# A change to a kernel

A Trainium2 kernel in raw Bass. Each change is traced through the code before it is run; then its result is given, and at the end why.

## The inputs

From the reference program:

~~~python
kernel_name = 'mk_adj_ffn_d1_adj_r2_70d53b'
~~~

The reference program's inputs, by name, type and shape:

~~~text
x: float32 [16, 512, 128]
adj: float32 [16, 512, 512]
L0_gnn_w_se: float32 [3, 128]
L0_gnn_b_se: float32 [3]
L0_gnn_conv1_w: float32 [128, 128, 1]
L0_gnn_bn1_g: float32 [128]
L0_gnn_bn1_b: float32 [128]
L0_gnn_bn1_m: float32 [128]
L0_gnn_bn1_v: float32 [128]
L0_gnn_conv2_w: float32 [128, 128, 17]
L0_gnn_bn2_g: float32 [128]
L0_gnn_bn2_b: float32 [128]
L0_gnn_bn2_m: float32 [128]
L0_gnn_bn2_v: float32 [128]
L0_gnn_w_msg: float32 [128, 128]
L0_gnn_b_msg: float32 [128]
L0_gnn_w_ih: float32 [384, 256]
L0_gnn_b_ih: float32 [384]
L0_gnn_w_hh: float32 [384, 128]
L0_gnn_b_hh: float32 [384]
L0_ffn_gamma: float32 [128]
L0_ffn_beta: float32 [128]
L0_ffn_Wr: float32 [128, 8]
L0_ffn_br: float32 [8]
L0_ffn_W1: float32 [8, 128, 256]
L0_ffn_b1: float32 [8, 256]
L0_ffn_W2: float32 [8, 256, 128]
L0_ffn_b2: float32 [8, 128]
~~~

## The kernel

This version passes the check below. Parts that the changes do not touch are left out, as marked.

~~~python
from contextlib import ExitStack
import numpy as np
import concourse.bass as bass
from concourse import mybir
F32 = mybir.dt.float32
F32R = mybir.dt.float32r
U32 = mybir.dt.uint32
I32 = mybir.dt.int32
ALU = mybir.AluOpType
ACT = mybir.ActivationFunctionType
AX = mybir.AxisListType
P = 128
# ... lines 13 to 16 left out
TAPS = 17
# ... lines 18 to 20 left out
EXPERTS = 8
HALVES = 2
TOP = 2
EPS = 1e-5
TILE = 256
TT = TILE // P
SLOTS = 4
FIRST = 4
RING = 2 * SLOTS
# ... lines 30 to 41 left out
R_W = P
# ... lines 43 to 45 left out
CONV_A = 3
# ... lines 47 to 54 left out
W2 = W1 + 16
BLOCKS = W2 + 16
WCOLS = BLOCKS * P
HALF = NODES // 2
PADDED = NODES + 2 * PAD
(V_G1, V_G2, V_V1, V_V2, V_B1, V_B2, V_M1, V_M2, V_IH, V_HH, V_GAMMA, V_BETA, V_SE, V_EB1, V_BR, V_BM,
 V_WR, V_EB2) = (0, 1, 2, 3, 4, 5, 6, 7, 8, 11, 14, 15, 16, 17, 33, 33 + EXPERTS, 34 + EXPERTS, 34 + 2 * EXPERTS)
VCOLS = V_EB2 + EXPERTS
# ... lines 63 to 72 left out
C_STEP = C_TID + NT
C_TRI8 = C_STEP + LAST
# ... lines 75 to 81 stand in the diff
DENSE_BUFFERS = 3
ROOT_STEPS = 3
# ... lines 84 to 114 left out
def gnn_moe(nc, x, adj_t, weights, vectors, consts, pads, routed, w_all, out):
# ... lines 116 to 118 left out
    with ExitStack() as ctx:
        def sb(name, shape, dt=F32):
            return ctx.enter_context(nc.sbuf_tensor(name, shape, dt))
        def bank(name):
            return ctx.enter_context(nc.psum_tensor(name, [P, 512], F32))
        def sem(name):
            return ctx.enter_context(nc.semaphore(name))
        with ExitStack() as early:
            def once(name, shape, dt=F32):
                return early.enter_context(nc.sbuf_tensor(name, shape, dt))
# ... lines 129 to 134 stand in the diff
        w_t = [sb(f"w_t{i}", [P, XCOLS], F32R) for i in range(RING)]
        yT = [sb(f"yT{i}", [P, TILE]) for i in range(2)]
        y_t = [sb(f"y_t{i}", [P, TT, P]) for i in range(RING)]
# ... lines 138 to 149 stand in the diff
        vec = sb("vec", [P, VCOLS])
        dv = sb("dv", [P, 10])
        cst = sb("cst", [P, CCOLS])
# ... lines 153 to 240 left out
        G0, G1, G2, H0, H1, Y, C2, M = (bank(n) for n in ("G0", "G1", "G2", "H0", "H1", "Y", "C2", "M"))
        DIST = (G2, G1, G0, M)
        LOGITS, RANKS, COUNTS = C2[:, 0:32], C2[:, 32:64], C2[:, 64:64 + EXPERTS]
        XT, HID, YO = (H1, G2), (H0, G0), (Y, G1)
        w_loaded, w_hi_done, w_lo_done = (
            {name: sem(f"{what}_{name}") for name in parts} for what in ("w_loaded", "w_hi", "w_lo"))
        vec_loaded, cst_loaded = sem("vec_loaded"), sem("cst_loaded")
# ... lines 248 to 255 stand in the diff
            sem, ("x_ln_loaded", "x_res_loaded", "adj_loaded", "out_set", "rows_out"))
        pe_xnT, pe_xT, pe_conv1, pe_s, pe_msg, pe_router, pe_dist, pe_rank, pe_conv2, pe_msgT = map(
            sem, ("pe_xnT", "pe_xT", "pe_conv1", "pe_s", "pe_msg", "pe_router", "pe_dist", "pe_rank",
                  "pe_conv2", "pe_msgT"))
        pe_conv_s = sem("pe_conv_s")
        pe_nmp, pe_r, pe_z, pe_hn, pe_n, pe_outT = map(sem, ("pe_nmp", "pe_r", "pe_z", "pe_hn", "pe_n", "pe_outT"))
        xnT_f32, xlT_f32, h1_f32, s_f32, msg_f32, msg_done, gap_tanh, uv_hi, exp_done = map(
            sem, ("xnT_f32", "xlT_f32", "h1_f32", "s_f32", "msg_f32", "msg_done", "gap_tanh", "uv_hi", "exp_done"))
        both_f32, xc_hi, nmp_hi, r_tanh, z_tanh, gh_f32, n_tanh = map(
            sem, ("both_f32", "xc_hi", "nmp_hi", "r_tanh", "z_tanh", "gh_f32", "n_tanh"))
        ln1_step, xl_ready, ln2_step, nb_done, xn_ready, x1_ready, rstd = map(
            sem, ("ln1_step", "xl_ready", "ln2_step", "nb_done", "xn_ready", "x1_ready", "rstd"))
        xlT_hi, xlT_split, odd_hi, odd_split = map(sem, ("xlT_hi", "xlT_split", "odd_hi", "odd_split"))
        rt_step, uv_split, a_prod, xc_pre, xc_split = map(
            sem, ("rt_step", "uv_split", "a_prod", "xc_pre", "xc_split"))
# ... lines 271 to 276 stand in the diff
        w_in = [sem(f"w_in{i}") for i in range(RING)]
        pe_xtT, xT_hi, xT_split, pe_h, gelu_done, pe_y, yT_done, pe_yT, own_step, own_done, y_done, added = map(
            sem, ("pe_xtT", "xT_hi", "xT_split", "pe_h", "gelu_done", "pe_y", "yT_done", "pe_yT", "own_step",
                  "own_done", "y_done", "added"))
# ... lines 281 to 284 left out
        def is_graph(g, n):
            return isinstance(g, int) and g == n
        def flat(tile):
            return tile[:, :, :].rearrange("p t d -> p (t d)")
        def tile_of(g, j):
            n = SLOTS * (g - FIRST) + j
            return n, n % RING, 16 * (n // RING + 1)
# ... lines 292 to 295 left out
        def last_items():
# ... lines 297 to 299 left out
            while n < STREAMED + LAST or k < len(dense):
                if n < STREAMED + LAST:
                    yield m, n, n % RING, 16 * (n // RING + 1)
                    m, n = m + 1, n + 1
                if n > STREAMED + SPACED or n == STREAMED + LAST:
                    for entry in dense[k:k + 1 + n % 2]:
# ... lines 306 to 311 stand in the diff
        def is_tile(item):
            return len(item) == 4
        def last_of_load(k):
            return max(item[0] for item in items if not is_tile(item) and item[4] == k)
# ... lines 316 to 324 left out
        def _(sp):
            def load(name):
                first, blocks, raw = parts[name]
                sp.dma_start(raw, weights[:, first * P:(first + blocks) * P]).then_inc(w_loaded[name], 16)
            sp.dma_start(x_ln[:], x_v[0]).then_inc(x_ln_loaded, 16)
            sp.dma_start(vec[:], vectors).then_inc(vec_loaded, 16)
            sp.dma_start(cst[:], consts).then_inc(cst_loaded, 16)
            for name in ("first", "conv_a", "conv_b"):
                load(name)
            sp.dma_start(adj[:], adj_v[0]).then_inc(adj_loaded, 16)
            load("gates")
# ... lines 336 to 343 stand in the diff
                sp.dma_start(xt[j][:], routed[bass.ds(at, TILE), :].rearrange("(t p) c -> p t c", p=P)).then_inc(
                    xt_in[j], 16)
                sp.dma_start(w_t[j][:].bitcast(F32), w_all[bass.ds(e, 1), :, :].rearrange("e p h -> p (e h)")).then_inc(
# ... lines 347 to 351 left out
            def dense_loads(k):
                if k >= DENSE_BUFFERS:
                    sp.wait_ge(pe_y, last_of_load(k - DENSE_BUFFERS) + 1)
                    sp.wait_ge(yT_done, last_of_load(k - DENSE_BUFFERS) + 1)
                e = DENSE_LOADS[k][0]
                sp.dma_start(wd[k % DENSE_BUFFERS][:].bitcast(F32), w_all[e, :, :]).then_inc(
                    wd_in[k % DENSE_BUFFERS], 16)
            def iteration(g, tail, more, moe):
                d = g - 1
                def next_loads(j):
                    n, slot, loads = tile_of(g + 1, j)
# ... lines 363 to 371 stand in the diff
                        sp.dma_start(out_v[d], x1[:]).then_inc(out_set, 16)
# ... lines 373 to 377 left out
                    sp.dma_start(x_ln[:], x_v[g + 2]).then_inc(x_ln_loaded, 16)
# ... lines 379 to 384 stand in the diff
                if FIRST - 1 <= g < GRAPHS - 1:
# ... lines 386 to 396 left out
            for e in range(EXPERTS):
                at = sp.value_load(t_pad[0:1, e:e + 1], min_val=e * REGION, max_val=e * REGION + TOKENS)
                sp.dma_start(routed[bass.ds(at, TILE), :], pads[0:TILE, :]).then_inc(pads_stored, 16)
# ... lines 400 to 421 left out
        def _(pe):
# ... lines 423 to 427 left out
            def transposes(psum, tile):
                for t in range(NT):
                    last = pe.transpose(psum[:, t * P:(t + 1) * P], tile[:, t * P:(t + 1) * P], ident)
                return last
            def row_transposes(psum, tile, blocks):
                for t in range(blocks):
                    last = pe.transpose(psum[:, t * P:(t + 1) * P], tile[:, t, 0:P], ident)
                return last
            def conv_sum(a, b):
                for i in range(a, b):
                    w = CONV_S + i if i < TAPS_B else CONV_A + i
                    last = product(C2[:, 0:HALF], w, cv_h[:, 2, i:i + HALF], cv_l[:, 2, i:i + HALF],
# ... lines 440 to 442 left out
            def conv_diff(a, b):
                for k in range(a, b):
                    h, i = divmod(k, TAPS_A)
                    last = product(C2[:, h * HALF:(h + 1) * HALF], CONV_A + k, cv_h[:, h, i:i + HALF],
                                   cv_l[:, h, i:i + HALF], start=(i == 0), stop=(k in (TAPS_A - 1, TAPS - 1)))
                if b == TAPS:
                    last.then_inc(pe_conv2, 1)
# ... lines 450 to 456 left out
            def hidden_products(psum, w, x_h, x_l):
                for h in range(HALVES):
# ... lines 459 to 461 left out
                    last = pe.matmul(half, w[:, (2 + h) * P:(3 + h) * P], x_h, start=False, stop=True)
                last.then_inc(pe_h, 1)
            def hidden(n, j, loads, m=None):
                m = n if m is None else m
                pe.wait_ge(xT_split, n + 1)
                pe.wait_ge(w_in[j], loads)
                if m > 0:
                    pe.wait_ge(gelu_done, m if m <= STREAMED else m - 1)
                hidden_products(HID[bank_set(m)], w_t[j], xT_h[n % 2][:], xT_l[n % 2][:])
            def dense_hidden(m, q, e, u, k):
                pe.wait_ge(xd_split, q + 1)
                pe.wait_ge(wd_in[k % DENSE_BUFFERS], 16 * (k // DENSE_BUFFERS + 1))
                pe.wait_ge(gelu_done, m - 1)
# ... lines 475 to 486 stand in the diff
                for t in range(TT):
                    last = pe.transpose(YO[bank_set(m)][:, TILE + t * P:TILE + (t + 1) * P],
                                        yT[m % 2][:, t * P:(t + 1) * P], ident)
                last.then_inc(pe_yT, 1)
            def first(g):
# ... lines 492 to 502 left out
            def iteration(g, tail, more, moe):
# ... lines 504 to 511 left out
                def tile_b(j):
                    if moe:
                        second(tile_of(g, j)[0], w_t[tile_of(g, j)[1]])
                if is_graph(g, 1):
                    pe.wait_ge(w1_loaded, 16)
                    for n in range(16):
# ... lines 518 to 523 stand in the diff
                    pe.wait_ge(w_lo_done["conv_a"], 1)
                pe.wait_ge(odd_split, g + 1)
                if tail:
# ... lines 527 to 536 left out
                if is_graph(g, 0):
                    pe.wait_ge(w_lo_done["conv_b"], 1)
                pe.wait_ge(both_f32, g + 1)
                pe.wait_ge(diff_split, g + 1)
# ... lines 541 to 548 stand in the diff
                if tail:
                    pe.wait_ge(x1_ready, d + 1)
                dist(2)
# ... lines 552 to 560 stand in the diff
                    row_transposes(G0, row, NT).then_inc(pe_xnT, 1)
                if is_graph(g, 0):
# ... lines 563 to 573 left out
                if tail:
                    pe.wait_ge(xnT_f32, d + 1)
                    pe.wait_ge(xc_pre, g + 1)
                    for t in range(NT):
                        last = pe.matmul(LOGITS[:, t * EXPERTS:(t + 1) * EXPERTS], xnT[:, t * P:(t + 1) * P], wr_g[:],
# ... lines 579 to 581 left out
                for j in range(NT):
                    pe.wait_ge(a_prod, NT * g + j + 1)
                    last = pe.matmul(G0[:], msg_t[:, j, :], ex[:, j, :], start=(j == 0), stop=(j == NT - 1))
# ... lines 585 to 616 left out
            pe.wait_ge(w_lo_done["first"], 1)
            first(0)
            head(0)
            run(iteration)
            g = GRAPHS - 1
            back(STREAMED - 1)
# ... lines 623 to 638 stand in the diff
                if 0 <= i - 1:
                    back(items[i - 1][0])
# ... lines 641 to 646 left out
                if i == AT_ROUTE:
                    pe.wait_ge(xnT_f32, g + 1)
                    for t in range(NT):
                        last = pe.matmul(M[:, t * EXPERTS:(t + 1) * EXPERTS], xnT[:, t * P:(t + 1) * P], wr_g[:],
                                         start=True, stop=True)
                    last.then_inc(pe_router, 1)
        @block.scalar
        def _(act):
            def w_hi_part(name):
                first, blocks, raw = parts[name]
# ... lines 657 to 660 left out
                nc.scalar.copy(w_hi[:, first * P:(first + blocks) * P], raw).then_inc(w_hi_done[name], 1)
            def turned(n, s=0, before=None):
                act.wait_ge(pe_xtT, n + 1)
                if n >= 2:
                    act.wait_ge(pe_h, n - 1 if before is None else before + 1)
                nc.scalar.copy(xT_h[n % 2][:], XT[s][:, 0:TILE]).then_inc(xT_hi, 1)
# ... lines 667 to 677 stand in the diff
                    act.wait_ge(pe_yT, m - 1)
                nc.scalar.activation(yT[m % 2][:], YO[bank_set(m)][:, 0:TILE], ACT.Identity,
                                     bias=w[:, X_B2:X_B2 + 1].bitcast(F32)).then_inc(yT_done, 1)
            def normalized_rows(d):
# ... lines 682 to 686 left out
                for t in range(NT):
                    last = nc.scalar.activation(row[:, t, 0:P], x1_of(d)[:, t, :], ACT.Identity, scale=rs[:, t:t + 1],
                                                bias=nb[:, t:t + 1])
                last.then_inc(xn_ready, 1)
# ... lines 691 to 693 left out
            def turned_hi(graph):
                act.wait_ge(pe_xT, graph + 1)
                nc.scalar.copy(xlT_h[:], M[:]).then_inc(xlT_hi, 1)
            def first(g):
# ... lines 698 to 702 left out
            def iteration(g, tail, more, moe):
                d = g - 1
                def tile_turned(j):
                    if (moe and (j < SLOTS or more)) or (g == FIRST - 1 and j == SLOTS):
                        turned(tile_of(g, j)[0])
                def tile_gelu(j):
                    if moe:
# ... lines 710 to 715 stand in the diff
                        results(n, w_t[n % RING])
                act.wait_ge(pe_s, g + 1)
                nc.scalar.activation(s_f[0:64, :], G2[0:64, :], ACT.Identity, bias=vec[0:64, V_SE:V_SE + 1])
                nc.scalar.activation(s_f[64:P, :], G2[64:P, :], ACT.Square,
                                     bias=vec[64:P, V_SE:V_SE + 1]).then_inc(s_f32, 1)
# ... lines 721 to 724 left out
                nc.scalar.copy(v_s[96:P, :], s_f[96:P, :]).then_inc(uv_hi, 1)
# ... lines 726 to 728 left out
                nc.scalar.activation(msg_f, G1[:], ACT.Relu, bias=vec[:, V_BM:V_BM + 1]).then_inc(msg_f32, 1)
# ... lines 730 to 732 left out
                nc.scalar.copy(xlT[:], M[:]).then_inc(xlT_f32, 1)
# ... lines 734 to 742 left out
                nc.scalar.copy(flat(msg_t), M[:]).then_inc(msg_done, 1)
                for j in range(NT):
                    act.wait_ge(pe_dist, NT * g + j + 1)
                    nc.scalar.activation(ex[:, j, :], DIST[j][:], ACT.Exp, scale=2.0).then_inc(exp_done, 1)
                if is_graph(g, 0):
# ... lines 748 to 753 stand in the diff
                    normalized_rows(d)
                tile_results(1)
                if tail:
                    act.wait_ge(pe_xnT, d + 1)
                    nc.scalar.copy(xnT[:], G0[:]).then_inc(xnT_f32, 1)
# ... lines 759 to 783 left out
                nc.scalar.activation(nn[:], tr[:], ACT.Tanh, bias=vec[:, V_IH + 2:V_IH + 3]).then_inc(n_tanh, 1)
# ... lines 785 to 790 left out
            act.wait_ge(dv_step, 6)
            first(0)
# ... lines 793 to 807 stand in the diff
                if i >= 0:
                    item = items[i]
                    results(item[0], w_t[item[2]] if is_tile(item) else wd[item[4] % DENSE_BUFFERS])
                if i == AT_SUM + 2:
                    normalized_rows(d)
                if i == AT_NORM:
                    act.wait_ge(pe_xnT, d + 1)
                    act.wait_ge(xd_split, DENSE - 1)
                    nc.scalar.copy(xnT[:], C2[:]).then_inc(xnT_f32, 1)
# ... lines 817 to 819 left out
        def _(pool):
            def w_lo_part(name):
                first, blocks, raw = parts[name]
# ... lines 823 to 896 left out
        def _(dve):
            def w_lo_part(name):
                first, blocks, raw = parts[name]
# ... lines 900 to 911 left out
            def over(ap, axis, shape):
                return ap.unsqueeze(axis).broadcast_to(shape)
            def carry_wait():
                nc.vector.memset(spare[:], 0.0)
            def statistics(src, which, step, g, scale, bias):
                for t in range(NT):
                    last = nc.vector.bn_stats(st[:, which, t, :], src[:, t, :])
# ... lines 919 to 921 left out
                for t in range(NT):
                    last = nc.vector.bn_aggr(mv[:, which, t, :], st[:, which, t, :])
# ... lines 924 to 927 left out
            def roots(g, a, b):
                first = (2 + 3 * ROOT_STEPS) * g
# ... lines 930 to 957 left out
            def normalize_x(graph):
                if graph == 0:
                    dve.wait_ge(rstd, 1)
                for t in range(NT):
                    last = nc.vector.tensor_scalar(xl[:, t, :], x_ln[:, t, :], mv[:, 1, t, 0:1],
                                                   rs[:, NT + t:NT + t + 1], ALU.subtract, ALU.mult)
                last.then_inc(xl_ready, 1)
            def split_lo(graph):
                dve.wait_ge(xlT_hi, graph + 1)
                nc.vector.tensor_tensor(xlT_l[:], M[:], xlT_h[:].bitcast(F32), ALU.subtract).then_inc(xlT_split, 1)
            def router_steps(d):
# ... lines 969 to 974 left out
                def choose(logits=LOGITS):
                    dve.wait_ge(pe_router, d + 1)
                    step(nc.vector.tensor_tensor(lg[:], logits.rearrange("p (t e) -> p t e", t=NT),
                                                 over(br_b[:], 1, [P, NT, EXPERTS]), ALU.add))
                    carry_wait()
                    for t in range(NT):
                        last = nc.vector.max(top[:, t, :], lg[:, t, :])
# ... lines 982 to 987 stand in the diff
                    step(nc.vector.tensor_copy(pick[:], top_i[:, :, 0:2]))
                    hots = hot[:, :, :, :].rearrange("p t k e -> p (t k) e")
                    picks = pick[:, :, :].rearrange("p t k -> p (t k)")
                    step(nc.vector.tensor_tensor(hots, over(cst[:, C_IOTA:C_IOTA + EXPERTS], 1, [P, NT * 2, EXPERTS]),
                                                 over(picks, 2, [P, NT * 2, EXPERTS]), ALU.is_equal))
# ... lines 993 to 1010 left out
                def place():
# ... lines 1012 to 1025 left out
                    step(nc.vector.tensor_tensor(hot_w[:], hot[:], over(RANKS.rearrange("p (t e) -> p t e", t=NT), 2,
                                                                        [P, NT, 2, EXPERTS]), ALU.mult))
                    step(nc.vector.tensor_reduce(at_f[:].rearrange("p t k -> p (t k)"),
# ... lines 1029 to 1035 stand in the diff
                done = [0]
                every = tiles == LAST
                def step(instruction, wait=True, beside=None):
                    done[0] += 1
                    instruction.then_inc(tab_step, 1)
                    if wait:
                        if beside:
                            next(beside, None)
                        dve.wait_ge(tab_step, first + done[0])
                def count():
                    step(nc.vector.tensor_scalar(t_c[:], COUNTS[0:1, :], float(TILE - 1) if every else 0.0, None,
                                                 ALU.add), wait=False)
                def tables(beside):
                    done[0] = 1
                    dve.wait_ge(tab_step, first + 1)
# ... lines 1051 to 1093 left out
                stack(v_s, s_f, C_DV, 96, P).then_inc(uv_split, 1)
            def tile_lo(n, s=0):
# ... lines 1096 to 1101 stand in the diff
                nc.vector.tensor_tensor(pick_w[n % 4][:], xt[j][:, :, R_W:R_W + EXPERTS],
                                        over(w_t[j][:, X_OH:X_OH + EXPERTS].bitcast(F32), 1, [P, TT, EXPERTS]),
                                        ALU.mult).then_inc(own_step, 1)
                dve.wait_ge(own_step, n + 1)
                nc.vector.tensor_reduce(own_w[n % 4][:], pick_w[n % 4][:], AX.X, ALU.add).then_inc(own_done, 1)
            def take_places(n, j, loads):
                dve.wait_ge(xt_in[j], loads)
                nc.vector.tensor_copy(ids[:, n - STREAMED, :], xt[j][:, :, R_ID].bitcast(U32))
            def weigh(n, m=None):
                m = n if m is None else m
                y = y_t[n % RING][:] if n < STREAMED else y_last[n - STREAMED]
                dve.wait_ge(pe_yT, m + 1)
                dve.wait_ge(own_done, n + 1)
                nc.vector.tensor_tensor(y, YO[bank_set(m)][:, TILE:2 * TILE].rearrange("p (t d) -> p t d", t=TT),
                                        over(own_w[n % 4][:], 2, [P, TT, P]), ALU.mult).then_inc(y_done, 1)
            def dense_weigh(m, q, e, u, k, before):
                if before is None:
                    dve.wait_ge(xn_ready, ROUTED + q + 1)
                    dve.wait_ge(rt_step, router_first(ROUTED + q + 1))
                else:
                    dve.wait_ge(y_done, before + 1)
                dve.wait_ge(pe_yT, m + 1)
                for i in range(TT):
                    t = u * TT + i
                    last = nc.vector.scalar_tensor_tensor(
                        out=x1_d[q][:, t, :], in0=YO[bank_set(m)][:, TILE + i * P:TILE + (i + 1) * P],
                        scalar=w_d[q][:, t, e:e + 1], in1=x1_d[q][:, t, :], op0=ALU.mult, op1=ALU.add)
                last.then_inc(y_done, 1)
            def dense_split(q):
# ... lines 1131 to 1133 left out
                nc.vector.tensor_tensor(xd_l[q][:], xnT[:], xd_h[q][:].bitcast(F32), ALU.subtract).then_inc(xd_split, 1)
# ... lines 1135 to 1145 left out
            def shift(d):
                nc.vector.scalar_tensor_tensor(out=nb[:], in0=mv[:, 0, :, 0], scalar=-1.0, in1=rs[:, 0:NT],
                                               op0=ALU.mult, op1=ALU.mult).then_inc(nb_done, 1)
            def first(g):
                dve.wait_ge(h1_f32, g + 1)
                split(h1[:, 1:PADDED:2], cv_h[:, 2, :], cv_l[:, 2, :], odd_hi, odd_split, g)
            def differences(g):
                nc.vector.tensor_tensor(diff[:, 0, :], h1[:, 0:PADDED:2], h1[:, 1:PADDED:2], ALU.subtract)
                nc.vector.tensor_tensor(diff[:, 1, :], h1[:, 2:PADDED + 2:2], h1[:, 1:PADDED:2],
                                    ALU.subtract).then_inc(diff_f32, 1)
                dve.wait_ge(diff_f32, g + 1)
                split(diff[:], cv_h[:, 0:2, :], cv_l[:, 0:2, :], diff_hi, diff_split, g)
# ... lines 1158 to 1185 stand in the diff
                def tile_weigh(j):
# ... lines 1187 to 1192 stand in the diff
                    residual_sum(d, G0)
                tile_own(0)
# ... lines 1195 to 1205 left out
                    normalize_x(g + 1)
                dve.wait_ge(adj_loaded, 16 * g + 16)
# ... lines 1208 to 1213 stand in the diff
                dve.wait_ge(xlT_f32, g + 1)
                if tail:
# ... lines 1216 to 1219 left out
                dve.wait_ge(pe_conv2, g + 1)
                dve.wait_ge(xc_base, g + 1)
# ... lines 1222 to 1227 stand in the diff
                nc.vector.scalar_tensor_tensor(out=xc_l[:], in0=xc[:], scalar=0.0, in1=xc_h[:].bitcast(F32),
# ... lines 1229 to 1234 stand in the diff
                if more and not is_graph(g, GRAPHS - 2):
                    statistics_x(g + 2)
                dve.wait_ge(nmp_hi, g + 1)
                nc.vector.tensor_tensor(nm_l, G0[:], nm_h.bitcast(F32), ALU.subtract).then_inc(nmp_split, 1)
# ... lines 1239 to 1246 left out
                nc.vector.scalar_tensor_tensor(out=tr[:], in0=tr[:], scalar=1.0, in1=gh[:], op0=ALU.add,
                                               op1=ALU.mult).then_inc(gate_step, 1)
# ... lines 1249 to 1251 left out
                nc.vector.scalar_tensor_tensor(out=gr[:], in0=tz[:], scalar=1.0, in1=xlT[:], op0=ALU.add,
                                               op1=ALU.mult).then_inc(gru_step, 1)
                if more:
                    first(g + 1)
# ... lines 1256 to 1261 stand in the diff
                dve.wait_ge(n_tanh, g + 1)
                nc.vector.scalar_tensor_tensor(out=tz[:], in0=tz[:], scalar=-1.0, in1=nn[:], op0=ALU.add,
                                               op1=ALU.mult).then_inc(gru_step, 1)
                dve.wait_ge(gru_step, 3 * g + 2)
                nc.vector.tensor_tensor(gr[:], gr[:], tz[:], ALU.subtract).then_inc(gru_step, 1)
# ... lines 1267 to 1313 left out
            nc.vector.tensor_copy(pre[:, NT, :], cst[:, C_START:C_START + EXPERTS])
            dve.wait_ge(pe_br, 1)
            nc.vector.tensor_tensor(br_b[:], H0[:, 16:16 + EXPERTS], vec[:, V_BR:V_BR + EXPERTS],
                                    ALU.add).then_inc(br_set, 1)
# ... lines 1318 to 1332 stand in the diff
                        weigh(item[1], item[0])
                    else:
                        half = (item[1], item[3])
                        dense_weigh(*item, sums.get(half))
# ... lines 1337 to 1342 left out
                if i == AT_NORM + 1:
# ... lines 1344 to 1349 stand in the diff
    import concourse.bacc as bacc
    from concourse.bass_utils import run_bass_kernel_spmd
    a = {k: np.asarray(v) for k, v in inputs.items()}
    g = {k.removeprefix("L0_gnn_"): v for k, v in a.items()}
# ... lines 1354 to 1402 left out
    w_all = nc.dram_tensor("w_all", (EXPERTS, P, XCOLS), F32, kind="Internal").ap()
# ... lines 1404 to 1407 left out
~~~

## The check

Each version is built for the chip and then run in the instruction-level simulator with its race detector on. The run must end, and the outputs must be finite and agree with the reference within bounds. A version can fail by a data race, a semaphore race, a deadlock, NaN or inf, wrong values, a read of memory that it has not written, or a refusal by the build. The simulator fills memory that was never written with NaN and refuses most reads of bytes that still belong to an earlier tile.

## Change 1, to the kernel above

~~~diff
--- before.py
+++ after.py
@@ -75,7 +75,8 @@
 C_OH = C_TRI8 + EXPERTS * EXPERTS
 CCOLS = C_OH + EXPERTS * EXPERTS
 X_W2 = 4 * P
-X_B1 = X_W2 + 2 * P
+X_W2_LO = X_W2 + 2 * P
+X_B1 = X_W2_LO + 2 * P
 X_B2 = X_B1 + HALVES
 X_OH = X_B2 + 1
 XCOLS = X_B1 + 16
@@ -129,6 +130,7 @@
             w_raw = once("w_raw", [P, (3 + TAPS + TAPS_B) * P])
             gates_raw = once("gates_raw", [P, 9 * P])
             w1_raw = once("w1_raw", [P, 16 * P])
+            w2_raw = once("w2_raw", [P, 16 * P])
             w_s = once("w_s", [P, EXPERTS, XCOLS], F32R)
             beta_b = once("beta_b", [P, P])
         xt = [sb(f"xt{i}", [P, TT, ROW]) for i in range(RING)]
@@ -138,12 +140,13 @@
         xT_h = [sb(f"xT_h{i}", [P, TILE], F32R) for i in range(2)]
         xT_l = [sb(f"xT_l{i}", [P, TILE], F32R) for i in range(2)]
         ge = [sb(f"ge{i}", [P, HALVES, TILE]) for i in range(2)]
+        ge_h = [sb(f"ge_h{i}", [P, HALVES, TILE], F32R) for i in range(2)]
+        ge_l = [sb(f"ge_l{i}", [P, HALVES, TILE], F32R) for i in range(2)]
         pick_w = [sb(f"pick_w{i}", [P, TT, EXPERTS]) for i in range(4)]
         own_w = [sb(f"own_w{i}", [P, TT]) for i in range(4)]
         wd = [sb(f"wd{i}", [P, XCOLS], F32R) for i in range(DENSE_BUFFERS)]
         xd_h = [sb(f"xd_h{i}", [P, NODES], F32R) for i in range(DENSE)]
         xd_l = [sb(f"xd_l{i}", [P, NODES], F32R) for i in range(DENSE)]
-        late_end = sb("late_end", [P, 512])
         pool_spare = sb("pool_spare", [P, LAST])
         w_hi = sb("w_hi", [P, SPLIT_BLOCKS * P], F32R)
         w_lo = sb("w_lo", [P, SPLIT_BLOCKS * P], F32R)
@@ -248,8 +251,8 @@
         conv_summed = sem("conv_summed")
         zeroed, rows_set = sem("zeroed"), sem("rows_set")
         dv_step, dv_pow = sem("dv_step"), sem("dv_pow")
-        w1_loaded, w2_loaded, w1_hi, w12_ready, w12_stored = map(
-            sem, ("w1_loaded", "w2_loaded", "w1_hi", "w12_ready", "w12_stored"))
+        w1_loaded, w2_loaded, w1_hi, w2_hi, w12_ready, w12_stored = map(
+            sem, ("w1_loaded", "w2_loaded", "w1_hi", "w2_hi", "w12_ready", "w12_stored"))
         beta_set, pe_br, br_set, pe_b1, b1_set = map(sem, ("beta_set", "pe_br", "br_set", "pe_b1", "b1_set"))
         pads_stored = sem("pads_stored")
         x_ln_loaded, x_res_loaded, adj_loaded, out_set, rows_out = map(
@@ -271,6 +274,7 @@
         diff_f32, diff_hi, diff_split = map(sem, ("diff_f32", "diff_hi", "diff_split"))
         nmp_split, gate_step, gru_step, xc_base = map(sem, ("nmp_split", "gate_step", "gru_step", "xc_base"))
         root_step = sem("root_step")
+        ge_hi, ge_dense_hi, ge_split = map(sem, ("ge_hi", "ge_dense_hi", "ge_split"))
         tab_step, xd_hi, xd_split = map(sem, ("tab_step", "xd_hi", "xd_split"))
         wd_in = [sem(f"wd_in{i}") for i in range(DENSE_BUFFERS)]
         xt_in = [sem(f"xt_in{i}") for i in range(RING)]
@@ -306,6 +310,7 @@
                         yield m, *entry
                         m, k = m + 1, k + 1
         items = list(last_items())
+        dense_number = {item[0]: i for i, item in enumerate(item for item in items if len(item) != 4)}
         number = {item[1]: item[0] for item in items if len(item) == 4}
         def bank_set(m):
             return 0 if m < STREAMED else m % 2
@@ -336,8 +341,7 @@
             sp.wait_ge(xl_ready, 1)
             sp.dma_start(x_ln[:], x_v[1]).then_inc(x_ln_loaded, 16)
             sp.dma_start(w1_raw[:], weights[:, W1 * P:(W1 + 16) * P]).then_inc(w1_loaded, 16)
-            sp.dma_start(w_s[:, :, X_W2:X_W2 + 2 * P].bitcast(F32),
-                         weights[:, W2 * P:(W2 + 16) * P].rearrange("p (e h) -> p e h", e=EXPERTS)).then_inc(w2_loaded, 16)
+            sp.dma_start(w2_raw[:], weights[:, W2 * P:(W2 + 16) * P]).then_inc(w2_loaded, 16)
             sp.dma_start(routed[DUMMY:DUMMY + TAKEN, :], pads[0:TAKEN, :]).then_inc(pads_stored, 16)
             sp.dma_start(out[TOKENS:TOKENS + TAKEN, :], pads[0:TAKEN, 0:P]).then_inc(out_set, 16)
             def tile_loads(j, at, e):
@@ -363,9 +367,6 @@
                     if n >= RING:
                         sp.wait_ge(added, 16 * TT * (n - RING + 1))
                     tile_loads(slot, *chosen[j])
-                if g == 1:
-                    sp.wait_ge(w12_ready, 2)
-                    sp.dma_start(w_all.rearrange("e p h -> p e h"), w_s[:].bitcast(F32)).then_inc(w12_stored, 16)
                 if tail:
                     sp.wait_ge(x1_ready, d + 1)
                     if d < ROUTED:
@@ -379,6 +380,9 @@
                 if FIRST - 1 <= g < GRAPHS - 1:
                     sp.wait_ge(tab_step, TAB_STEPS * (g - 2))
                 sp.dma_start(x_res[:], x_v[g]).then_inc(x_res_loaded, 16)
+                if g == 2:
+                    sp.wait_ge(w12_ready, 3)
+                    sp.dma_start(w_all.rearrange("e p h -> p e h"), w_s[:].bitcast(F32)).then_inc(w12_stored, 16)
                 if g == FIRST - 1:
                     sp.wait_ge(w12_stored, 16)
                     sp.wait_ge(pads_stored, 16)
@@ -475,12 +479,15 @@
                 cols = slice(u * TILE, (u + 1) * TILE)
                 hidden_products(HID[bank_set(m)], wd[k % DENSE_BUFFERS], xd_h[q][:, cols], xd_l[q][:, cols])
             def second(m, w):
-                pe.wait_ge(gelu_done, m + 1)
+                pe.wait_ge(ge_split, m + 1)
                 if m > 0:
                     pe.wait_ge(y_done, m if m <= STREAMED else m - 1)
+                y = YO[bank_set(m)][:, 0:TILE]
                 for h in range(HALVES):
-                    last = pe.matmul(YO[bank_set(m)][:, 0:TILE], w[:, X_W2 + h * P:X_W2 + (h + 1) * P].bitcast(F32),
-                                     ge[m % 2][:, h, :], start=(h == 0), stop=(h == HALVES - 1))
+                    w_hs, w_ls = (w[:, first + h * P:first + (h + 1) * P] for first in (X_W2, X_W2_LO))
+                    pe.matmul(y, w_hs, ge_h[m % 2][:, h, :], start=(h == 0), stop=False)
+                    pe.matmul(y, w_hs, ge_l[m % 2][:, h, :], start=False, stop=False)
+                    last = pe.matmul(y, w_ls, ge_h[m % 2][:, h, :], start=False, stop=(h == HALVES - 1))
                 last.then_inc(pe_y, 1)
             def back(m):
                 pe.wait_ge(yT_done, m + 1)
@@ -518,6 +525,8 @@
                         last = pe.matmul(H0[:, n:n + 1], w1_raw[:, n * P:(n + 1) * P], vec[:, V_BETA:V_BETA + 1],
                                          start=True, stop=True)
                     last.then_inc(pe_b1, 1)
+                if is_graph(g, FIRST):
+                    pe.wait_ge(b1_set, 1)
                 tile_a(0)
                 if is_graph(g, 0):
                     pe.wait_ge(w_lo_done["conv_s"], 1)
@@ -541,8 +550,6 @@
                 conv_diff(0, 4)
                 if is_graph(g, 0):
                     pe.wait_ge(rows_set, 1)
-                if is_graph(g, 1):
-                    pe.wait_ge(b1_set, 1)
                 pe.wait_ge(uv_split, g + 1)
                 dist(0)
                 dist(1)
@@ -552,9 +559,8 @@
                 pe.wait_ge(msg_done, g + 1)
                 dist(3)
                 tile_a(1)
-                conv_diff(4, 14)
+                conv_diff(4, TAPS)
                 tile_b(1)
-                conv_diff(14, TAPS)
                 if tail:
                     pe.wait_ge(xn_ready, d + 1)
                     pe.wait_ge(exp_done, NT * g + 3)
@@ -623,16 +629,16 @@
             pe.wait_ge(nmp_split, GRAPHS)
             pe.wait_ge(r_tanh, GRAPHS)
             pe.wait_ge(z_tanh, GRAPHS)
-            for i in range(-2, len(items) + 1):
-                if i + 2 < len(items) and is_tile(items[i + 2]):
-                    m, n, j, loads = items[i + 2]
+            for i in range(-3, len(items) + 1):
+                if i + 3 < len(items) and is_tile(items[i + 3]):
+                    m, n, j, loads = items[i + 3]
                     turn(n, j, loads, bank_set(m), 1 + (n > STREAMED))
-                if 0 <= i + 1 < len(items):
-                    if is_tile(items[i + 1]):
-                        m, n, j, loads = items[i + 1]
+                if 0 <= i + 2 < len(items):
+                    if is_tile(items[i + 2]):
+                        m, n, j, loads = items[i + 2]
                         hidden(n, j, loads, m)
                     else:
-                        dense_hidden(*items[i + 1])
+                        dense_hidden(*items[i + 2])
                 if 0 <= i < len(items):
                     item = items[i]
                     second(item[0], w_t[item[2]] if is_tile(item) else wd[item[4] % DENSE_BUFFERS])
@@ -667,11 +673,17 @@
             def gelu(m, w):
                 act.wait_ge(pe_h, m + 1)
                 if m >= 2:
-                    act.wait_ge(pe_y, m - 1)
+                    act.wait_ge(ge_split, m - 1)
                 for h in range(HALVES):
                     last = nc.scalar.activation(ge[m % 2][:, h, :], HID[bank_set(m)][:, h * TILE:(h + 1) * TILE], ACT.Gelu,
                                                 bias=w[:, X_B1 + h:X_B1 + h + 1].bitcast(F32))
                 last.then_inc(gelu_done, 1)
+            def hidden_hi(n, m=None):
+                m = n if m is None else m
+                act.wait_ge(gelu_done, m + 1)
+                if m >= 2:
+                    act.wait_ge(pe_y, m - 1)
+                nc.scalar.copy(ge_h[m % 2][:], ge[m % 2][:]).then_inc(ge_hi, 1)
             def results(m, w):
                 act.wait_ge(pe_y, m + 1)
                 if m >= 2:
@@ -710,6 +722,7 @@
                         n, slot, loads = tile_of(g, j)
                         act.wait_ge(w_in[slot], loads)
                         gelu(n, w_t[slot])
+                        hidden_hi(n)
                 def tile_results(j):
                     n = tile_of(g, 0)[0] + j
                     if moe and n >= 0:
@@ -748,6 +761,10 @@
                     act.wait_ge(w1_loaded, 16)
                     nc.scalar.activation(w_s[:, :, 0:2 * P], w1_raw[:].rearrange("p (e h) -> p e h", e=EXPERTS),
                                          ACT.Copy, scale=vec[:, V_GAMMA:V_GAMMA + 1]).then_inc(w1_hi, 1)
+                if is_graph(g, 1):
+                    act.wait_ge(w2_loaded, 16)
+                    nc.scalar.copy(w_s[:, :, X_W2:X_W2 + 2 * P],
+                                   w2_raw[:].rearrange("p (e h) -> p e h", e=EXPERTS)).then_inc(w2_hi, 1)
                 tile_gelu(1)
                 tile_turned(2)
                 if tail:
@@ -793,15 +810,16 @@
             run(iteration)
             d = GRAPHS - 1
             results(STREAMED - 1, w_t[(STREAMED - 1) % RING])
-            for i in range(-2, len(items)):
-                if i + 2 < len(items) and is_tile(items[i + 2]):
-                    m, n, j, loads = items[i + 2]
+            for i in range(-3, len(items)):
+                if i + 3 < len(items) and is_tile(items[i + 3]):
+                    m, n, j, loads = items[i + 3]
                     turned(n, bank_set(m), number[n - 2] if n - 2 in number else n - 2)
-                if i + 1 >= 0 and i + 1 < len(items):
-                    item = items[i + 1]
+                if 0 <= i + 2 < len(items):
+                    item = items[i + 2]
                     if is_tile(item):
                         act.wait_ge(w_in[item[2]], item[3])
                         gelu(item[0], w_t[item[2]])
+                        hidden_hi(item[1], item[0])
                     else:
                         act.wait_ge(wd_in[item[4] % DENSE_BUFFERS], 16 * (item[4] // DENSE_BUFFERS + 1))
                         gelu(item[0], wd[item[4] % DENSE_BUFFERS])
@@ -982,6 +1000,7 @@
                     step(last)
                     step(nc.vector.tensor_tensor(gap[:], top[:, :, 0], top[:, :, 1], ALU.subtract), wait=False)
                     assert done[0] == ROUTER_GAP
+                def take_two():
                     for t in range(NT):
                         last = nc.vector.max_index(top_i[:, t, :], top[:, t, :], lg[:, t, :])
                     step(last)
@@ -1029,7 +1048,7 @@
                                                  hot_w[:, :, :, :].rearrange("p t k e -> p (t k) e"), AX.X, ALU.add))
                     step(nc.vector.tensor_copy(at_u[:], at_f[:].rearrange("p t k -> p (t k)")), wait=False)
                     assert done[0] == ROUTER_STEPS
-                return choose, place
+                return choose, take_two, place
             def table_steps(d, tiles, table):
                 start, expert = t_start[table], t_expert[table]
                 first = TAB_STEPS * (d - 1)
@@ -1096,6 +1115,15 @@
                 dve.wait_ge(xT_hi, n + 1)
                 nc.vector.tensor_tensor(xT_l[n % 2][:], XT[s][:, 0:TILE], xT_h[n % 2][:].bitcast(F32),
                                         ALU.subtract).then_inc(xT_split, 1)
+            def hidden_lo(m, hi_done, count):
+                dve.wait_ge(hi_done, count)
+                nc.vector.tensor_tensor(ge_l[m % 2][:], ge[m % 2][:], ge_h[m % 2][:].bitcast(F32),
+                                        ALU.subtract).then_inc(ge_split, 1)
+            def dense_hidden_split(m):
+                dve.wait_ge(gelu_done, m + 1)
+                dve.wait_ge(pe_y, m - 1)
+                nc.vector.tensor_copy(ge_h[m % 2][:], ge[m % 2][:]).then_inc(ge_dense_hi, 1)
+                hidden_lo(m, ge_dense_hi, dense_number[m] + 1)
             def own_weight(n, j, loads):
                 dve.wait_ge(w_in[j], loads)
                 dve.wait_ge(xt_in[j], loads)
@@ -1158,28 +1186,37 @@
             def iteration(g, tail, more, moe):
                 d = g - 1
                 if tail:
-                    choose, place = router_steps(d)
+                    choose, take_two, place = router_steps(d)
                     if 0 < d < ROUTED:
                         count = table_of(d)[0]
-                if is_graph(g, 1):
-                    dve.wait_ge(w1_hi, 1)
-                    nc.vector.scalar_tensor_tensor(
-                        out=w_s[:, :, 2 * P:4 * P], in0=w1_raw[:].rearrange("p (e h) -> p e h", e=EXPERTS),
-                        scalar=vec[:, V_GAMMA:V_GAMMA + 1], in1=w_s[:, :, 0:2 * P].bitcast(F32), op0=ALU.mult,
-                        op1=ALU.subtract).then_inc(w12_ready, 1)
-                    dve.wait_ge(w2_loaded, 16)
-                    dve.wait_ge(pe_b1, 1)
-                    nc.vector.tensor_tensor(w_s[:, :, X_B1:X_B1 + HALVES].bitcast(F32),
-                                            H0[:, 0:16].rearrange("p (e h) -> p e h", h=HALVES),
-                                            vec[:, V_EB1:V_EB1 + 16].rearrange("p (e h) -> p e h", h=HALVES),
-                                            ALU.add).then_inc(b1_set, 1)
-                    nc.vector.tensor_copy(w_s[:, :, X_B2].bitcast(F32), vec[:, V_EB2:V_EB2 + EXPERTS])
-                    nc.vector.tensor_copy(w_s[:, :, X_OH:X_OH + EXPERTS].bitcast(F32),
-                                          cst[:, C_OH:C_OH + 64].rearrange("p (e f) -> p e f", f=EXPERTS))
-                    nc.vector.memset(w_s[:, :, X_OH + EXPERTS:].bitcast(F32), 0.0).then_inc(w12_ready, 1)
+                def expert_weights():
+                    if is_graph(g, 1):
+                        dve.wait_ge(w1_hi, 1)
+                        nc.vector.scalar_tensor_tensor(
+                            out=w_s[:, :, 2 * P:4 * P], in0=w1_raw[:].rearrange("p (e h) -> p e h", e=EXPERTS),
+                            scalar=vec[:, V_GAMMA:V_GAMMA + 1], in1=w_s[:, :, 0:2 * P].bitcast(F32), op0=ALU.mult,
+                            op1=ALU.subtract).then_inc(w12_ready, 1)
+                        dve.wait_ge(pe_b1, 1)
+                        nc.vector.tensor_tensor(w_s[:, :, X_B1:X_B1 + HALVES].bitcast(F32),
+                                                H0[:, 0:16].rearrange("p (e h) -> p e h", h=HALVES),
+                                                vec[:, V_EB1:V_EB1 + 16].rearrange("p (e h) -> p e h", h=HALVES),
+                                                ALU.add).then_inc(b1_set, 1)
+                        nc.vector.tensor_copy(w_s[:, :, X_B2].bitcast(F32), vec[:, V_EB2:V_EB2 + EXPERTS])
+                        nc.vector.tensor_copy(w_s[:, :, X_OH:X_OH + EXPERTS].bitcast(F32),
+                                              cst[:, C_OH:C_OH + 64].rearrange("p (e f) -> p e f", f=EXPERTS))
+                        nc.vector.memset(w_s[:, :, X_OH + EXPERTS:].bitcast(F32), 0.0).then_inc(w12_ready, 1)
+                    if is_graph(g, 2):
+                        dve.wait_ge(w2_hi, 1)
+                        nc.vector.tensor_tensor(
+                            w_s[:, :, X_W2_LO:X_W2_LO + 2 * P], w2_raw[:].rearrange("p (e h) -> p e h", e=EXPERTS),
+                            w_s[:, :, X_W2:X_W2 + 2 * P].bitcast(F32), ALU.subtract).then_inc(w12_ready, 1)
                 def tile_split(j):
                     if (moe and (j < SLOTS or more)) or (g == FIRST - 1 and j == SLOTS):
                         tile_lo(tile_of(g, j)[0])
+                def tile_hidden(j):
+                    if moe:
+                        n = tile_of(g, j)[0]
+                        hidden_lo(n, ge_hi, n + 1)
                 def tile_own(j):
                     if moe:
                         own_weight(*tile_of(g, j))
@@ -1187,6 +1224,7 @@
                     n = tile_of(g, 0)[0] + j
                     if moe and n >= 0:
                         weigh(n)
+                tile_hidden(0)
                 tile_split(1)
                 operands_lo(g)
                 if tail:
@@ -1208,6 +1246,8 @@
                 for j in range(NT):
                     dve.wait_ge(exp_done, NT * g + j + 1)
                     nc.vector.tensor_tensor(ex[:, j, :], ex[:, j, :], adj[:, j, :], ALU.mult).then_inc(a_prod, 1)
+                    if j == 0:
+                        tile_hidden(1)
                 tile_split(2)
                 tile_own(1)
                 dve.wait_ge(both_f32, g + 1)
@@ -1222,6 +1262,7 @@
                 nc.vector.scalar_tensor_tensor(out=pairs, in0=C2[:].rearrange("p (h m) -> p m h", h=2),
                                                scalar=dv[:, D_SC2:D_SC2 + 1], in1=pairs, op0=ALU.mult,
                                                op1=ALU.add).then_inc(xc_pre, 1)
+                expert_weights()
                 if more:
                     split_lo(g + 1)
                 dve.wait_ge(xc_hi, g + 1)
@@ -1229,6 +1270,9 @@
                                                op0=ALU.max, op1=ALU.subtract).then_inc(xc_split, 1)
                 if tail:
                     choose()
+                tile_hidden(2)
+                if tail:
+                    take_two()
                     if d >= ROUTED:
                         dense_split(d - ROUTED)
                 tile_weigh(1)
@@ -1256,6 +1300,7 @@
                 dve.wait_ge(pe_n, g + 1)
                 dve.wait_ge(gate_step, 2 * g + 1)
                 nc.vector.tensor_tensor(tr[:], tr[:], C2[:], ALU.add).then_inc(gate_step, 1)
+                tile_hidden(3)
                 tile_split(4)
                 tile_weigh(2)
                 tile_own(3)
@@ -1318,15 +1363,21 @@
             dve.wait_ge(br_set, 1)
             run(iteration)
             d = GRAPHS - 1
-            choose, place = router_steps(d)
+            choose, take_two, place = router_steps(d)
             sums = {}
             dve.wait_ge(pe_nmp, GRAPHS)
-            for i in range(-2, len(items) + 1):
-                if i + 2 < len(items) and is_tile(items[i + 2]):
-                    m, n, j, loads = items[i + 2]
+            for i in range(-3, len(items) + 1):
+                if i + 3 < len(items) and is_tile(items[i + 3]):
+                    m, n, j, loads = items[i + 3]
                     tile_lo(n, bank_set(m))
                     take_places(n, j, loads)
                     own_weight(n, j, loads)
+                if 0 <= i + 1 < len(items):
+                    item = items[i + 1]
+                    if is_tile(item):
+                        hidden_lo(item[0], ge_hi, item[1] + 1)
+                    else:
+                        dense_hidden_split(item[0])
                 if i >= 1:
                     item = items[i - 1]
                     if is_tile(item):
@@ -1344,6 +1395,7 @@
                     dense_split(DENSE - 1)
                 if i == AT_ROUTE + 1:
                     choose(M[:, 0:NT * EXPERTS])
+                    take_two()
                 if i == AT_ROUTE + 2:
                     place()
 def kernel(**inputs):
~~~

### Trace

1. Hunks in order.
- Constants: X_W2_LO = 768, X_B1 = 1024, XCOLS = 784 to 1040.
- SBUF: `w2_raw`, `ge_h`, `ge_l` added; `late_end` dropped; `w_s`, `w_t`, `wd` widen.
- Semaphores: `w2_hi`, `ge_hi`, `ge_dense_hi`, `ge_split`; table `dense_number`.
- SP: W2 goes to `w2_raw`; the `w_all` store moves from g=1 to g=2 and waits for 3.
- PE: `second` makes three F32R products per half; the `b1_set` wait moves to graph FIRST; `tile_b(1)` follows all of `conv_diff`; the last loop starts at -3, with `turn` at i+3 and `hidden` at i+2.
- ACT: `gelu` waits `ge_split`; `hidden_hi`, the W2 copy and the loop offsets are new.
- DVE: `hidden_lo`, `dense_hidden_split`, `expert_weights`, `tile_hidden`, `take_two`; in the last loop `tile_lo`, `take_places` and `own_weight` move to i+3.

2. Does the overlay still hold without `late_end`? If TAPS_B is 8, early bytes are w_raw 14336, gates 4608, w1 8192, w2 8192, w_s 8*1040*4 = 33280 and beta_b 512: 69120. Late buffers without xt: w_t 33280, yT 2048, y_t 8192, xT_h and xT_l 4096, ge/ge_h/ge_l 12288, pick/own 288, wd 12480: 72672. This exceeds 69120 before xt and xd are added, so `w_hi` and what follows lie beyond the early region. The whole SBUF total cannot be formed; net growth is about 17 KiB.

3. Are the overlaid bytes free? Tile loads follow `sp.wait_ge(w12_stored, 16)` at g=3. `xT_h`, `ge`, `ge_h`, `ge_l` are written only after chains from `xt_in` and `w_in`. Closed for the printed writers.

4. Expert weights. ACT writes X_W2 from `w2_raw` at g=1 and increments `w2_hi`. DVE at g=2 waits it and writes X_W2_LO. `w12_ready` is incremented by the high/low difference, by the memset after B1, B2 and OH, and by W2 low: 3. All columns are filled: 0:256, 256:512, 512:768, 768:1024, then 2+1+8+5 = 16. SP waits for 3 at g=2 after issuing x_res for g=2, so a residual load is not held behind it. DVE reaches the block after `xc_pre`. Whether a later SP load of g=2 is needed earlier is in left-out lines; nothing printed shows a cycle.

5. H0. PE writes `H0[:, n:n+1]` at g=1 and DVE reads it in `expert_weights`. The printed next H0 writer is `HID[0]` in `hidden`, at graph 4, behind `b1_set`. The remaining PE uses of H0 are in left-out lines.

6. Operands. `w_hs`, `w_ls`, `ge_h`, `ge_l` are all F32R; shapes are 128x128 and 128x256. One accumulation group: start only at h=0 first product, stop only at the last. The Trainium skill's page on PSUM says the first matmul clears the written bits of the whole bank; the transposes into `YO[:, TILE:]` clear bits too, but `second` is issued as one unbroken group, so its sum survives. The old transposed columns keep their data and are guarded by `y_done`.

7. Buffers ge, streamed. `gelu(m)` rewrites ge[m%2] after `ge_split >= m-1`, the split of m-2, itself after `ge_hi` of m-2. `hidden_hi(m)` rewrites ge_h after `pe_y >= m-1`, the second of m-2. ge_l inherits that through `ge_hi`. For m=0 and 1 there is no wait and no prior use. Covered.

8. Counts in the last loop. Tiles use `ge_hi` at item[1]+1, since dense items do not raise it; dense items use `dense_number[m] + 1` on their own semaphore. `ge_split` rises once per m in DVE order. None of these semaphores has two unordered incrementers.

9. Cycle in the streamed part? DVE after product j=0 waits `ge_hi` of tile 1. ACT reaches it after four exps, which need PE's `dist(3)`; PE then issues `tile_a(1)`. None of these needs product j=1. `second(1)` follows `conv_diff(4, TAPS)`, whose result DVE wants after the split. Tile 2 is split after `choose()`. No cycle printed.

10. Cycle in the last loop, middle trip i. PE: turn i+3, hidden i+2, second i, back i-1. `hidden(i+2)` wants gelu(i), ACT trip i-2. `second(i)` wants split i, DVE trip i-1. ACT: gelu(i+2) wants split i; `hidden_hi(i+2)` wants second(i), which PE issues on trip i independently of ACT's later `results(i)`. DVE: dense split of i+1 wants second(i-1). At i=-1, split of items[0] wants ACT trip -2. All advance.

11. Rings indexed by n after the longer lookahead. xT_h and xT_l have two slots; `turned` waits the hidden of tile n-2. `own_w` and `pick_w` have four: `own_weight` writes `own_w[n % 4]`, `weigh` reads it. Is slot n%4 free three items ahead? At trip i DVE first runs `own_weight(n, j, loads)` for items[i+3], and only later `weigh(item[1], item[0])` for items[i-1]. With tiles in a row, items[i+3] is tile n and items[i-1] is tile n-4: the same slot. Before the change the lookahead was 2, so tile n-3 was weighed on that trip: four slots were exactly enough.

12. By hand, with S = STREAMED. Trip i=1: items[4] is tile S+4 if nothing dense comes between; it writes own_w[S%4]. Then items[0], tile S, is weighed with own_w[S%4], now tile S+4's weights. `dve.wait_ge(own_done, n + 1)` is a lower bound, so it does not object. Trip i=0 similarly: tile S+3 writes the slot of tile S-1, whose weighing is neither in the printed preamble nor in the printed part of the loop.

13. Do such runs occur? `last_items` gives dense entries only once `n > STREAMED + SPACED`, so SPACED+1 tiles come first. The collision at i=1 needs SPACED of at least 4; at i=0 it needs at least 3 and tile S-1's weighing on trip 0 or later. SPACED is left out. Once dense entries interleave, at least one stands between tiles and the slots suffice. In the streamed part, at most one own weight is ahead, so it is sound.

14. What would show? Write and read are both on DVE in order, and `own_done` orders write to read, so no race is reported. Values stay finite; 256 rows take another tile's expert weights, with a large error.

15. Weighing. Weights, split counts and trips close. The open risks are the `own_w` slot reused one item early, dependent on SPACED, then SBUF space and unseen SP ordering. The own-weight ring was sized for the former distance and was not enlarged, so the forecast is wrong values, with real doubt from the left-out constant.

Verdict before the run: it gives wrong values (chance of passing: 46 in 100).

### Result

The version failed with a data race.

~~~text
RaceCondition: Single-core race (core 0)
READ(own_w0) without proper synchronization with prior op WRITE(own_w0) which is DVE instruction #1861, but this READ is only synchronized with DVE instructions through #1860.
Prior Instruction I-13832 : DVE TensorReduce wait:S[own_step]>=53 out=[dt.float32@own_w0_set:[[2, 128], [1, 2]]] in=[dt.float32@pick_w0_set:[[16, 128], [8, 2], [1, 8]]] op=AluOpType.add axis=AxisListType.X  update:S[own_done]++1
Current Instruction I-13837 : DVE TensorTensor wait:S[own_done]>=49 out=[dt.float32@adj_set:[[2048, 128], [1, 256]]] in=[dt.float32@Y_set+256:[[512, 128], [1, 256]], dt.float32@own_w0_set:[[2, 128], [1, 2], [0, 128]]] op=AluOpType.mult  update:S[y_done]++1
~~~

## Trying a fix

Step 11 found it, and step 12 counts it. The write of `own_w0` waits `own_step` for 53, so it is tile 52's; the read waits `own_done` for 49, so it is tile 48's. Own weights must again run two items ahead, which needs no larger ring.

~~~diff
--- before.py
+++ after.py
@@ -1372,4 +1372,6 @@
                     tile_lo(n, bank_set(m))
                     take_places(n, j, loads)
+                if 0 <= i + 2 < len(items) and is_tile(items[i + 2]):
+                    m, n, j, loads = items[i + 2]
                     own_weight(n, j, loads)
                 if 0 <= i + 1 < len(items):
~~~

With tiles in a row, `own_weight` now handles tile n on the trip that weighs tile n-3, so tile n-4 has left the slot, as before the change. Every tile keeps one call, in the same order, so `own_step` and `own_done` keep their counts, and no SBUF is added. The remaining risk is a hidden second fault: dense hidden products and bank reuse also moved one trip earlier, and their release points partly lie in left-out lines. Chance of passing: 80 in 100.

The patched version passed the check.

The pass confirms that the data race is gone; the patched version was not run on a chip. The patch cures the fault, since tile n-4 is weighed one trip before tile n's own weight is written, and adds no wait. It gives up the third trip of lookahead for `own_weight` alone. Placing that call below `weigh` in its trip would likely serve too, but trip 0 rests on left-out lines.

## Why change 1 failed

The rule is that a read needs a wait or an explicit drain that covers the last write of its bytes before it, on the same engine too. The message supplies it, and the slot arithmetic comes from the code. The old loop took `items[i + 2]`, so tiles in a row were three apart at the weighing, and that protected the same lines.

A chip would be harmed (not run): the later tile's weights are written over the earlier tile's before these are read. The Trainium skill's VectorE page adds that the DRAIN makes no same-engine read-after-write safe.

The trace in hindsight. Steps 11 to 13 reached the true place, on condition of `SPACED`. Step 14 went wrong. It said that write and read are "both on DVE in order, and `own_done` orders write to read, so no race is reported".

That pairs the read with its own tile's write. The write in question is tile n+4's, and `dve.wait_ge(own_done, n + 1)` stops four increments short of it. Step 12 had already called this wait a lower bound, and step 14 did not carry that over. Same-engine order was assumed to satisfy the checker. The waits that the kernel places between its own DVE instructions, such as `dve.wait_ge(own_step, n + 1)`, and the VectorE page both speak against that.

The wrong weights predicted in step 14 do follow from the code, but the race is met first. The byte sums of step 2, recounted, stand, and the pass of the patched version settles for this check the doubts of step 15 about SBUF space and SP ordering.

To carry over. When a software-pipelined loop gains a trip of lookahead, recount every ring indexed by the item number against write-ahead distance plus read-behind distance. Where a slot is overwritten early, check whether the reader's wait, another wait or an explicit drain between the two covers that later write, even on the same engine: if none does, a race is reported; if one does, the read still takes the wrong item's data, so the distance or the ring must be mended and not the wait.
